# A change to a kernel

A Trainium2 kernel in Tile for eight cores. Each change is traced through the code before it is run; then its result is given, and at the end why.

## The inputs

From the reference program:

~~~python
kernel_name = 'mk_macaron_d1_jaxref_r8_79d78f'
~~~

The reference program's inputs, by name, type and shape, before any split over the cores:

~~~text
L0_attn_x: bfloat16 [8, 512, 128]
L0_attn_w1_w: bfloat16 [128, 128]
L0_attn_w1_b: bfloat16 [128]
L0_attn_v1_w: bfloat16 [128, 128]
L0_attn_v1_b: bfloat16 [128]
L0_attn_w2_w: bfloat16 [128, 128]
L0_attn_w2_b: bfloat16 [128]
L0_attn_conv_w: bfloat16 [128, 1, 3]
L0_attn_A: bfloat16 [64, 64]
L0_attn_Bm: bfloat16 [64, 128]
L0_attn_Cm: bfloat16 [128, 64]
L0_attn_ln1_g: bfloat16 [128]
L0_attn_ln1_b: bfloat16 [128]
L0_attn_ln2_g: bfloat16 [128]
L0_attn_ln2_b: bfloat16 [128]
L0_attn_ff1_w: bfloat16 [256, 128]
L0_attn_ff1_b: bfloat16 [256]
L0_attn_ff2_w: bfloat16 [128, 256]
L0_attn_ff2_b: bfloat16 [128]
L0_ffn_gate_w: bfloat16 [128, 8]
L0_ffn_gate_b: bfloat16 [8]
L0_ffn_w1: bfloat16 [8, 128, 512]
L0_ffn_b1: bfloat16 [8, 512]
L0_ffn_w2: bfloat16 [8, 512, 128]
L0_ffn_b2: bfloat16 [8, 128]
L0_ffn_ws1: bfloat16 [128, 512]
L0_ffn_bs1: bfloat16 [512]
L0_ffn_ws2: bfloat16 [512, 128]
L0_ffn_bs2: bfloat16 [128]
~~~

## The kernel

This version passes the check below.

~~~python
from concourse import bass, mybir
from concourse.kernels.custom_comms.mesh import tile_mesh_allgather_device
BF = mybir.dt.bfloat16
F32 = mybir.dt.float32
ALU = mybir.AluOpType
ACTF = mybir.ActivationFunctionType
ET = mybir.EngineType
EPS = 1e-5
P = 128
S = 512
NE = 8
HB = 4
NG = 4
BIG = 1e30
FOLD = 2
def input_shard_spec():
    return {"L0_attn_x": (("core_a", "core_b", "hbm"), None, None)}
class Buf:
    def __init__(self, pool, shape, dtype=None):
        self.pool, self.shape, self.dtype = pool, shape, dtype
        self.t = None
        self.ops = []
    def __getitem__(self, ix):
        return self.t[ix]
class Pool:
    def __init__(self, slots):
        self.slots = slots
    def find(self, lat):
        best = None
        for s in self.slots:
            t = 0.0
            if s[1] is not None:
                for p in s[1].ops:
                    if p.fin is None:
                        t = None
                        break
                    t = max(t, p.fin + lat)
            if t is not None and (best is None or t < best[0]):
                best = (t, s)
        return best
    def take(self, slot, buf):
        slot[1] = buf
        v, m = slot[0], 1
        for d in buf.shape[1:]:
            m *= d
        if buf.dtype is not None:
            v = v[:].bitcast(buf.dtype)
        v = v[0 : buf.shape[0], 0:m]
        if len(buf.shape) == 3:
            v = v.rearrange("p (a b) -> p a b", a=buf.shape[1])
        return v
class Op:
    __slots__ = ("i", "eng", "fn", "deps", "users", "prio", "bufs", "n", "fin", "by", "share", "xfer", "tag")
class Plan:
    CROSS, SAME = 195.0, 125.0
    SHIFT = {}
    def __init__(self, tc, nc):
        self.tc, self.nc = tc, nc
        self.ops, self.writer, self.readers, self.kept = [], {}, {}, []
        self.eng = {"PE": nc.tensor, "ACT": nc.scalar, "DVE": nc.vector, "POOL": nc.gpsimd, "SP": nc.sync}
        self.cols, self.ones, self.banks = {}, None, []
        self.tag = "load"
        self.free0 = {"PE": 0.0, "ACT": 1314.0, "DVE": 46.0, "POOL": 433.0, "SP": 0.0}
    def key(self, k):
        if isinstance(k, (str, int, Buf)):
            return k
        if isinstance(k, tuple):
            return tuple(self.key(j) for j in k)
        self.kept.append(k)
        return ("#", id(k))
    def op(self, eng, fn, r=(), w=(), prio=50.0, xfer=None):
        r, w = [self.key(j) for j in r], [self.key(j) for j in w]
        o = Op()
        o.i, o.fn, o.prio, o.xfer, o.tag = len(self.ops), fn, prio + self.SHIFT.get(self.tag, 0.0), xfer, self.tag
        o.eng = eng if isinstance(eng, dict) else {eng[0]: eng[1]}
        deps = {}
        for k in r:
            if k in self.writer:
                deps[self.writer[k].i] = self.writer[k]
            self.readers.setdefault(k, []).append(o)
        for k in w:
            for d in self.readers.get(k, ()):
                if d is not o:
                    deps[d.i] = d
            if k in self.writer:
                deps[self.writer[k].i] = self.writer[k]
            self.writer[k] = o
            self.readers[k] = []
        o.deps = list(deps.values())
        o.users, o.fin, o.by, o.bufs = [], None, None, []
        for d in o.deps:
            d.users.append(o)
        o.n = len(o.deps)
        for k in r + w:
            k = k[0] if isinstance(k, tuple) else k
            if isinstance(k, Buf) and k not in o.bufs:
                o.bufs.append(k)
                k.ops.append(o)
        self.ops.append(o)
        return o
    def pe(self, cols, fn, share=1.0, **kw):
        o = self.op(("PE", cols), fn, **kw)
        o.share = share
        return o
    TICK, PHASE, ENTRY = 3413.0, 1943.0, 3150.0
    def pe_rate(self, t):
        k = int((t + self.PHASE) // self.TICK)
        if self.cols.get(k - 1, 0.0) < self.ENTRY:
            return 0.834
        return 0.514 if self.cols.get(k - 2, 0.0) >= self.ENTRY else 0.418
    def pe_count(self, t, cols):
        k = int((t + self.PHASE) // self.TICK)
        self.cols[k] = self.cols.get(k, 0.0) + cols
    def fill(self, t0, t1):
        bank = next((b for b in self.banks if self.bank_free(b, t0)), None)
        if bank is None:
            return t0
        tag, n = Buf(None, None), 0
        while True:
            c = 128 * self.pe_rate(t0) + 2
            if t0 + c > t1:
                break
            if not self.dry:
                self.nc.tensor.matmul(bank[0][:, 0:P], self.ones[:], self.ones[:], start=True, stop=True)
            self.pe_count(t0, 128)
            t0 += c
            n += 1
        if n:
            o = Op()
            o.fin = t0
            tag.ops = [o]
            bank[1] = tag
        return t0
    def bank_free(self, b, t):
        return b[1] is None or all(p.fin is not None and p.fin + self.CROSS <= t for p in b[1].ops)
    def act(self, n, fn, **kw):
        return self.op(("ACT", 55 + 0.833 * n), fn, **kw)
    def dve(self, cost, fn, **kw):
        return self.op(("DVE", cost), fn, **kw)
    def pool(self, cost, fn, **kw):
        return self.op(("POOL", cost), fn, **kw)
    def dma(self, xfer, fn, q="SP", **kw):
        return self.op((q, 379.0 if q == "SP" else 531.0), fn, xfer=xfer, **kw)
    def reset(self):
        self.cols = {}
        for o in self.ops:
            o.n, o.fin, o.by = len(o.deps), None, None
            for b in o.bufs:
                b.t = None
                for slot in b.pool.slots:
                    slot[1] = None
    def emit(self, dry=False):
        self.dry = dry
        self.reset()
        free = dict(self.free0)
        dma_free, sent = 0.0, {"SP": [], "POOL": []}
        ready = [o for o in self.ops if o.n == 0]
        left = len(self.ops)
        while left:
            best, cands = None, []
            for o in ready:
                slot, ok = 0.0, True
                for b in o.bufs:
                    if b.t is None:
                        f = b.pool.find(self.CROSS)
                        if f is None:
                            ok = False
                            break
                        slot = max(slot, f[0])
                if not ok:
                    continue
                pick = None
                for e, c in o.eng.items():
                    st = max(free[e], slot)
                    if o.xfer is not None and len(sent[e]) >= 8:
                        st = max(st, sent[e][-8])
                    for d in o.deps:
                        lat = 0.0 if (d.by == e and e in ("PE", "SP")) else (self.SAME if d.by == e else self.CROSS)
                        st = max(st, d.fin + lat)
                    if e == "PE":
                        c = c * self.pe_rate(st) + 6
                    if pick is None or st + c < pick[0] + pick[2]:
                        pick = (st, e, c)
                for b in o.bufs:
                    for d in b.ops:
                        if d.fin is not None and d.by != pick[1] and d.fin + self.CROSS > pick[0]:
                            pick = (d.fin + self.CROSS, pick[1], pick[2])
                cands.append((pick, o))
                if best is None or pick[0] < best:
                    best = pick[0]
            assert cands, "no instruction can be placed"
            eng = min(cands, key=lambda x: (x[0][0], x[1].prio, x[1].i))[0][1]
            mine = [x for x in cands if x[0][1] == eng]
            key = lambda x: (x[1].prio, x[0][0], x[1].i)
            top = min((x for x in mine if x[0][0] <= best + self.window(x[1], eng)), key=key)
            if top[0][0] > best + 60.0:
                early = [x for x in mine if x is not top and x[0][0] + x[0][2] <= top[0][0] + 30.0]
                if early:
                    top = min(early, key=key)
            (st, e, c), o = top
            if e == "PE":
                if st - free[e] > 80.0 and self.ones is not None:
                    self.fill(max(free[e], 450.0), st - 20.0)
                self.pe_count(st, o.share * o.eng[e])
            o.by, o.fin = e, st + c
            free[e] = st + c
            if o.xfer is not None:
                at = st + c + (650.0 if e == "SP" else 1180.0)
                late = 0.0 if e == "SP" else min(800.0, max(0.0, dma_free + 400.0 - at))
                dma_free = max(dma_free, at) + o.xfer
                o.fin = dma_free + late + 900.0 - self.CROSS
                sent[e].append(o.fin)
            for b in o.bufs:
                if b.t is None:
                    b.t = b.pool.take(b.pool.find(self.CROSS)[1], b)
            if not dry:
                o.fn(self.eng[e], e)
            ready.remove(o)
            left -= 1
            for u in o.users:
                u.n -= 1
                if u.n == 0:
                    ready.append(u)
        self.span = max(o.fin for o in self.ops)
        return self.span
    HOLD = {"PE": 100.0, "ACT": 250.0, "DVE": 150.0, "POOL": 200.0, "SP": 0.0}
    def window(self, o, eng):
        return self.HOLD[eng] if o.prio < 2.0 or 4.0 <= o.prio < 6.0 else 60.0
class K:
    pass
def kernel(tc, ins, outs):
    nc = tc.nc
    k = K()
    with tc.sbuf_pool(name="const", bufs=1) as cp, tc.psum_pool(name="psum", bufs=1) as pp:
        k.tc, k.nc, k.cp = tc, nc, cp
        banks = [[pp.tile([P, S], F32, name=f"bank{i}"), None] for i in range(8)]
        k.banks = banks
        k.h, k.y, k.m = Pool(banks[0:3]), Pool(banks[3:5]), Pool(banks[5:8] + banks[4::-1])
        k.hs = Pool([[cp.tile([P, S], BF, name=f"hs{i}"), None] for i in range(6)])
        k.nt = k.nf = k.nr = k.nm = 0
        pl = k.pl = Plan(tc, nc)
        build(k, ins, outs)
        with tc.manual_schedule(engines={ET.PE, ET.Activation, ET.DVE, ET.Pool, ET.SP}):
            pl.emit()
def sb(k, shape, dtype, name=None):
    k.nt += 1
    return k.cp.tile(shape, dtype, name=f"{name or 't'}_{k.nt}")
def copy_to(out, in_):
    def fn(e, n):
        if n == "ACT":
            e.copy(out() if callable(out) else out, in_() if callable(in_) else in_)
        else:
            e.tensor_copy(out() if callable(out) else out, in_() if callable(in_) else in_)
    return fn
def evac(n, dve):
    return {"ACT": 55 + 0.833 * n, "DVE": dve}
def build(k, ins, outs):
    nc, pl = k.nc, k.pl
    g_ = lambda n: ins["L0_attn_" + n]
    f_ = lambda n: ins["L0_ffn_" + n]
    def load(out, in_, xfer, key, q="SP"):
        pl.dma(xfer, lambda e, n: e.dma_start(out=out, in_=in_), q=q, w=[key], prio=0)
    xa = sb(k, [P, NG, P], BF, "x")
    xg = [xa[:, g] for g in range(NG)]
    xv = g_("x")[0].rearrange("(c p) d -> p c d", p=P)
    gate_r = sb(k, [P, NE], BF, "gate_r")
    gate_b = sb(k, [1, NE], BF, "gate_b")
    bias_r = sb(k, [1, 9, S], BF, "bias_r")
    w1r = sb(k, [P, 9, S], BF, "w1r")
    w1bc = sb(k, [P, 9, S], BF, "w1bc")
    w2 = sb(k, [P, 9, HB, P], BF, "w2")
    w1v = f_("w1")
    w2v = f_("w2").rearrange("e (p b) d -> p e b d", p=P)
    k.w2 = w2
    def load_w1(a, b):
        load(w1r[:, a:b, :], w1v[a:b].rearrange("e d h -> d e h"), 390 * (b - a), ("w1r", a))
        if a >= FOLD:
            load(
                w1bc[:, a:b, :],
                w1v[a:b, 0:1, :].rearrange("e o h -> o e h").broadcast_to([P, b - a, S]),
                390 * (b - a),
                ("w1bc", a),
            )
    def load_w2(a, b):
        load(w2[:, a:b], w2v[:, a:b], 390 * (b - a), ("w2", a))
    A1b = sb(k, [P, P], BF, "A1b")
    b2r = sb(k, [9, P], BF, "b2r")
    Bm = sb(k, [P, P], BF, "Bm")
    Cm = sb(k, [P, P], BF, "Cm")
    zcol = sb(k, [P, 1], F32, "zcol")
    pl.dve(16, lambda e, n: e.memset(zcol[:], 0.0), w=["zcol"], prio=0)
    def zero(t, key, c, pr):
        v = t.bitcast(F32) if t.dtype == BF else t
        def fn(e, n):
            if n == "ACT":
                p0 = t.base_partition() if callable(getattr(t, "base_partition", None)) else 0
                e.copy(v, zcol[p0 : p0 + v.shape[0], :].broadcast_to(list(v.shape)))
            else:
                e.memset(v, 0.0)
        pl.op({"POOL": 20 + 0.86 * c, "DVE": 20 + 1.05 * c, "ACT": 93 + 0.833 * c}, fn, r=["zcol"], w=[key], prio=pr)
    k.zero = zero
    zero(A1b[:], "A", 64, 0.1)
    zero(Bm[64:128, :], "Bm", 64, 0.6)
    zero(Cm[:, 64:128], "Cm", 32, 0.6)
    w1w = sb(k, [P, P], BF, "w1w")
    v1w = sb(k, [P, P], BF, "v1w")
    w2w = sb(k, [P, P], BF, "w2w")
    ff1w = sb(k, [P, 2, P], BF, "ff1w")
    ff2w = sb(k, [P, 2 * P], BF, "ff2w")
    bcs = sb(k, [P, 2, P], BF, "bcs")
    cw = sb(k, [P, 3], BF, "cw")
    cols = sb(k, [P, 4], BF, "cols")
    crow = sb(k, [1, 3, P], BF, "crow")
    brow = sb(k, [P, 6, P], BF, "brow")
    pl.pool(420, lambda e, n: e.memset(brow[:].bitcast(F32), 0.0), w=[("brow", j) for j in (0, 3, 4)], prio=2)
    w1brow = sb(k, [1, P], BF, "w1brow")
    k.bcs = bcs
    def load_bc(i, n, q="POOL"):
        load(bcs[:, i, :], g_(n)[None, :].broadcast_to([P, P]), 182, ("bc", i), q)
    def load_x(a, b):
        load(xa[:, a:b], xv[:, a:b], 182 * (b - a), ("x", a))
    wkey = {8: 8}
    for a in range(0, 8, 2):
        wkey[a] = wkey[a + 1] = a
    k.wkey = wkey
    k.w1k = lambda ex: [(("w1p", ex), i) for i in range(2)] if ex < FOLD else [("w1p", ex)]
    xkey = [("x", 0), ("x", 1), ("x", 1), ("x", 1)]
    load_x(0, 1)
    load_w1(0, 2)
    load(bias_r[:, 0:8, :], f_("b1")[None, :, :], 25, ("bias", 0))
    load_x(1, NG)
    load_w2(0, 2)
    load_w1(2, 4)
    load(w1w[:], g_("w1_w")[:, :], 182, "w1w")
    load_w2(2, 4)
    load(Bm[0:64, :], g_("Bm")[:, :], 91, "Bm")
    load_w1(4, 6)
    load(v1w[:], g_("v1_w")[:, :], 182, "v1w")
    load_w2(4, 6)
    load(Cm[:, 0:64], g_("Cm")[:, :], 91, "Cm")
    load(cw[:], g_("conv_w")[:, 0, :], 56, "cw")
    load_w1(6, 8)
    load(crow[:], g_("conv_w").rearrange("o u j -> u j o"), 200, "crow")
    load_w2(6, 8)
    load(w1r[:, 8, :], f_("ws1")[:, :], 390, ("w1r", 8))
    load(w1bc[:, 8, :], f_("ws1")[0:1, :].broadcast_to([P, S]), 390, ("w1bc", 8))
    load(bias_r[:, 8, :], f_("bs1")[None, :], 3, ("bias", 8))
    load(w2[:, 8], f_("ws2").rearrange("(p b) d -> p b d", p=P), 390, ("w2", 8))
    load(w2w[:], g_("w2_w")[:, :], 182, "w2w")
    load(ff1w[:], g_("ff1_w").rearrange("(b p) d -> p b d", p=P), 364, "ff1w")
    load(ff2w[:], g_("ff2_w")[:, :], 182, "ff2w")
    load(cols[:, 2:3], g_("ln2_g")[:, None], 56, ("cols", 2))
    load(cols[:, 3:4], g_("ln2_b")[:, None], 56, ("cols", 3))
    load(brow[0:1, 4:6, :], g_("ff1_b").rearrange("(u b p) -> u b p", u=1, p=P), 2, ("brow", 4))
    load_bc(0, "w2_b", "SP")
    load_bc(1, "ff2_b", "SP")
    k.neghalf = sb(k, [P, 8], F32, "neghalf")
    pl.dve(20, lambda e, n: e.memset(k.neghalf[:], -0.5), w=["neghalf"], prio=0)
    ones = sb(k, [P, P], BF, "ones")
    pl.dve(141, lambda e, n: e.memset(ones[:], 1.0), w=["ones"], prio=0)
    k.ident = sb(k, [P, P], BF, "ident")
    pl.pool(
        333,
        lambda e, n: e.affine_select(
            out=k.ident[:], in_=ones[:], pattern=[[-1, P]], compare_op=ALU.is_equal, fill=0.0, base=0,
            channel_multiplier=1,
        ),
        r=["ones"], w=["ident"], prio=0,
    )
    warm = sb(k, [P, 1], F32, "warm")
    pl.act(
        47, lambda e, n: e.activation(out=warm[:], in_=k.neghalf[:, 0:1], func=ACTF.Gelu), r=["neghalf"], w=["warm"], prio=0
    )
    pl.ones, pl.banks = ones, k.banks
    NX = 6
    k.xn = [sb(k, [P, P], BF, f"xn{i}") for i in range(NX)]
    k.xn_i = 0
    for i in range(NX):
        pl.pool(30, (lambda t: lambda e, n: e.memset(t[:, 0:1], 1.0))(k.xn[i]), w=[("xn", i)], prio=3)
    k.cbf = [sb(k, [P, P], BF, f"cbf{i}") for i in range(4)]
    k.cb_i = 0
    for i in range(4):
        pl.pool(88, (lambda t: lambda e, n: e.memset(t[:].bitcast(F32), 0.0))(k.cbf[i]), w=[("cbf", i)], prio=3)
    load(gate_r[:], f_("gate_w")[:, :], 56, "gate_r", "POOL")
    load(gate_b[:], f_("gate_b")[None, :], 1, "gate_b", "POOL")
    load(A1b[0:64, 0:64], g_("A")[:, :], 46, "A", "POOL")
    def late(out, in_, xfer, key):
        pl.dma(xfer, lambda e, n: e.dma_start(out=out, in_=in_), q="POOL", r=[k.front], w=[key], prio=8)
    pl.tag = "gate"
    k.gatep = sb(k, [P, NE], BF, "gatep")
    mt = sb(k, [P, P], BF, "mt")
    pl.op({"POOL": 240, "DVE": 100}, copy_to(mt[:], k.ident[:]), r=["ident"], w=["mt"], prio=1)
    pl.op(
        {"POOL": 240, "DVE": 100},
        lambda e, n: e.tensor_scalar(
            out=mt[0:1, :], in0=k.ident[0:1, :], scalar1=1.0, scalar2=None, op0=ALU.subtract),
        r=["ident"], w=["mt"], prio=1,
    )
    gps = Buf(k.m, [P, NE])
    pl.pe(8, lambda e, n: e.matmul(gps[:], mt[:], gate_r[:], start=True, stop=True), r=["mt", "gate_r"], w=[gps], prio=1)
    pl.dve(73, lambda e, n: e.tensor_copy(k.gatep[:], gps[:]), r=[gps], w=["gatep"], prio=1)
    pl.dve(71, lambda e, n: e.tensor_copy(k.gatep[0:1, :], gate_b[:]), r=["gate_b"], w=["gatep"], prio=1)
    xT = [ffn_front(k, xg[g], xkey[g], (0.5, 1.505, 3.3, 3.4)[g]) for g in range(NG)]
    late(cols[:, 0:1], g_("ln1_g")[:, None], 56, ("cols", 0))
    late(cols[:, 1:2], g_("ln1_b")[:, None], 56, ("cols", 1))
    late(w1brow[:], g_("w1_b")[None, :], 1, "w1brow")
    late(brow[0:1, 3, :], g_("v1_b")[None, :], 1, ("brow", 3))
    late(b2r[0:8, :], f_("b2")[:, :], 11, "b2")
    late(b2r[8:9, :], f_("bs2")[None, :], 1, "bs2")
    k.w1p = [sb(k, [P, S], BF, f"w1p{e}") for e in range(9)]
    def fold(ex):
        pl.tag = f"fold{ex}"
        pr = 1.5 + ex * 0.01
        if ex < FOLD:
            for i in range(2):
                c = slice(i * S // 2, (i + 1) * S // 2)
                wps = Buf(k.h, [P, S // 2])
                pl.pe(
                    S // 2,
                    (lambda c, wps: lambda e, n: e.matmul(wps[:], mt[:], w1r[:, ex, c], start=True, stop=True))(c, wps),
                    r=[("w1r", wkey[ex]), "mt"], w=[wps], prio=pr,
                )
                pl.op(
                    evac(S // 2, 330), (lambda c, wps: copy_to(k.w1p[ex][:, c], lambda: wps[:]))(c, wps), r=[wps],
                    w=[(("w1p", ex), i)], prio=pr if ex else 0.4,
                )
                pl.op(
                    {"DVE": 135, "ACT": 306, "POOL": 290},
                    (lambda c: copy_to(k.w1p[ex][0:1, c], bias_r[:, ex, c]))(c),
                    r=[("bias", 0)], w=[(("w1p", ex), i)], prio=pr if ex else 0.4,
                )
            return
        else:
            pl.dve(
                335,
                lambda e, n: e.tensor_tensor(
                    out=k.w1p[ex][:], in0=w1r[:, ex, :], in1=w1bc[:, ex, :], op=ALU.subtract),
                r=[("w1r", wkey[ex]), ("w1bc", wkey[ex])], w=[("w1p", ex)], prio=pr,
            )
        pl.op(
            {"DVE": 202, "POOL": 560},
            lambda e, n: e.tensor_copy(k.w1p[ex][0:1, :], bias_r[:, ex, :]),
            r=[("bias", ex // 8 * 8)], w=[("w1p", ex)], prio=pr,
        )
    for ex in range(9):
        fold(ex)
    pl.tag = "misc"
    k.b2e = sb(k, [P, P], BF, "b2e")
    pl.pool(88, lambda e, n: e.memset(k.b2e[:].bitcast(F32), 0.0), w=["b2e"], prio=3)
    pl.dve(100, lambda e, n: e.tensor_copy(k.b2e[0:9, :], b2r[:]), r=["b2", "bs2"], w=["b2e"], prio=3)
    pl.dve(
        100,
        lambda e, n: e.tensor_scalar(out=k.b2e[0:8, :], in0=b2r[0:8, :], scalar1=2.0, scalar2=None, op0=ALU.mult),
        r=["b2"], w=["b2e"], prio=3,
    )
    k.hnT = sb(k, [P, S + 2], BF, "hnT")
    k.xcT = sb(k, [P, 8 + S], BF, "xcT")
    k.H1 = sb(k, [P, 64 + S + 8], BF, "H1")
    k.H2 = sb(k, [P, 128 + S + 64], BF, "H2")
    k.H3 = sb(k, [P, S], BF, "H3")
    pl.pool(30, lambda e, n: e.memset(k.hnT[:, 0:1], 0.0), w=[("hnT", -1)], prio=9)
    pl.pool(30, lambda e, n: e.memset(k.hnT[:, S + 1 : S + 2], 0.0), w=[("hnT", NG)], prio=9)
    pl.pool(35, lambda e, n: e.memset(k.xcT[:, 0:8], 0.0), w=[("xcT", -1)], prio=9)
    pl.pool(88, lambda e, n: e.memset(k.H1[:, 0:72], 0.0), w=[("H1", -1)], prio=9)
    pl.pool(188, lambda e, n: e.memset(k.H2[:, 0:192], 0.0), w=[("H2", -1)], prio=9)
    rt, x1 = [], []
    for g in range(NG):
        rt.append(router(k, xT[g], (1.515, 1.525, 3.5, 3.55)[g]))
    for g in range(NG):
        x1.append(ffn(k, xg[g], xkey[g], xT[g], rt[g], (3.5, 3.6, 10.0, 11.0)[g], 2.9 + 0.01 * g))
    ssm_prep(k, A1b, Bm, Cm, 3)
    attn_prep(k, w1w, v1w, w2w, ff1w, ff2w, cw, cols, crow, w1brow, brow, mt, 9)
    zb = [attn_ln(k, x1[g], g, 4 + 0.1 * g) for g in range(NG)]
    x3 = [attn(k, x1[g], zb[g], g, 5 + 0.1 * g) for g in range(NG)]
    ov = outs[0].rearrange("b (c p) d -> p b c d", p=P)
    for g in range(NG):
        fr = ffn_front(k, x3[g], x3[g], 5.06 + 0.1 * g)
        r = router(k, fr, 5.07 + 0.1 * g)
        mine = sb(k, [P, P], BF, f"mine{g}")
        ffn(k, x3[g], x3[g], fr, r, 20 + g, 4.9, out=mine)
        every = sb(k, [P, 8, P], BF, f"every{g}")
        def gather(e, n, every=every, mine=mine):
            tile_mesh_allgather_device(
                k.tc, every[:], mine[:], "R p f -> S p R f", replica_groups=[list(range(8))]
            )
        pl.pool(1500, gather, r=[mine], w=[every], prio=30 + g)
        pl.op(
            ("SP", 400.0),
            (lambda every, g: lambda e, n: e.dma_start(out=ov[:, :, g, :], in_=every[:]))(every, g),
            r=[every], w=[("out", g)], prio=30 + g, xfer=730.0,
        )
def ln_stats(k, x, key, prio):
    pl = k.pl
    st = sb(k, [P, 6], F32, "st")
    mv = sb(k, [P, 2], F32, "mv")
    pl.dve(202, lambda e, n: e.bn_stats(out=st[:], in_=x[:]), r=[key], w=[st], prio=prio)
    pl.dve(75, lambda e, n: e.bn_aggr(out=mv[:], in_=st[:]), r=[st], w=[mv], prio=prio)
    return mv
def rsqrt_of(k, mv, pairs, prio):
    pl = k.pl
    m = len(pairs)
    ve = sb(k, [P, m], F32, "ve")
    r = sb(k, [P, m], F32, "rs")
    for i, (mul, add) in enumerate(pairs):
        pl.dve(
            69,
            (lambda i, mul, add: lambda e, n: e.tensor_scalar(
                out=ve[:, i : i + 1], in0=mv[:, 1:2], scalar1=mul, scalar2=add, op0=ALU.mult, op1=ALU.add))(i, mul, add),
            r=[mv], w=[(ve, i)], prio=prio,
        )
    pl.pool(
        345 + 160 * m, lambda e, n: e.tensor_tensor(out=r[:], in0=ve[:], in1=k.neghalf[:, 0:m], op=ALU.pow),
        r=["neghalf"] + [(ve, i) for i in range(m)], w=[r], prio=prio,
    )
    return r
def norm_T(k, x, key, mv, r, out, okey, prio):
    pl = k.pl
    i = k.xn_i % len(k.xn)
    k.xn_i += 1
    xn = k.xn[i]
    pl.dve(
        223 if x.dtype == BF else 256,
        lambda e, n: e.tensor_scalar(
            out=xn[:, 1:P], in0=x[:, 1:P], scalar1=mv[:, 0:1], scalar2=r[:, 0:1], op0=ALU.subtract, op1=ALU.mult),
        r=[key, mv, r], w=[("xn", i)], prio=prio,
    )
    ps = Buf(k.m, [P, P], BF)
    pl.pe(P, lambda e, n: e.transpose(ps[:], xn[:], k.ident[:]), r=[("xn", i), "ident"], w=[ps], prio=prio)
    pl.op(evac(P, 131), copy_to(out, lambda: ps[:]), r=[ps], w=[okey], prio=prio)
def ffn_front(k, x, key, prio):
    k.pl.tag = f"front{k.nf}"
    k.nf += 1
    mv = ln_stats(k, x, key, prio)
    r = rsqrt_of(k, mv, [(1.0, EPS)], prio)
    if prio == 0.5:
        k.front = r
    xT = sb(k, [P, P], BF, "xT")
    norm_T(k, x, key, mv, r, xT[:], xT, prio)
    return xT
def router(k, xT, prio):
    pl = k.pl
    pl.tag = f"router{k.nr}"
    k.nr += 1
    lps = Buf(k.m, [P, NE])
    pl.pe(8, lambda e, n: e.matmul(lps[:], xT[:], k.gatep[:], start=True, stop=True), r=[xT, "gatep"], w=[lps], prio=prio)
    m8 = sb(k, [P, 8], F32, "m8")
    pl.dve(73, lambda e, n: e.max(out=m8[:], in_=lps[:]), r=[lps], w=[m8], prio=prio)
    s = sb(k, [P, 1], F32, "s")
    pl.dve(
        130,
        lambda e, n: e.tensor_scalar(out=s[:], in0=m8[:, 0:1], scalar1=m8[:, 1:2], scalar2=-0.5, op0=ALU.add, op1=ALU.mult),
        r=[m8], w=[s], prio=prio,
    )
    th = sb(k, [P, NE], F32, "th")
    pl.act(115, lambda e, n: e.activation(out=th[:], in_=lps[:], func=ACTF.Tanh, bias=s[:]), r=[lps, s], w=[th], prio=prio)
    pl.dve(14, lambda e, n: e.memset(m8[:, 2:8], BIG), r=[], w=[m8], prio=prio)
    rep = sb(k, [P, NE], F32, "rep")
    pl.dve(
        77, lambda e, n: e.match_replace(out=rep[:], in_to_replace=m8[:], in_values=lps[:], imm_value=-BIG),
        r=[m8, lps], w=[rep], prio=prio,
    )
    q = sb(k, [P, NE], F32, "q")
    pl.dve(
        73, lambda e, n: e.tensor_scalar(out=q[:], in0=rep[:], scalar1=-0.5 * BIG, scalar2=0.25, op0=ALU.is_lt, op1=ALU.mult),
        r=[rep], w=[q], prio=prio,
    )
    comb = sb(k, [P, 9], F32, "comb")
    pl.pool(30, lambda e, n: e.memset(comb[:, 8:9], 1.0), w=[(comb, 8)], prio=prio)
    pl.dve(
        77,
        lambda e, n: e.scalar_tensor_tensor(
            out=comb[:, 0:8], in0=th[:], scalar=1.0, in1=q[:], op0=ALU.add, op1=ALU.mult),
        r=[th, q], w=[comb], prio=prio,
    )
    i = k.cb_i % len(k.cbf)
    k.cb_i += 1
    cbf = k.cbf[i]
    pl.pool(131, lambda e, n: e.tensor_copy(cbf[:, 0:9], comb[:]), r=[comb, (comb, 8)], w=[("cbf", i)], prio=prio)
    cps = Buf(k.m, [P, P], BF)
    pl.pe(P, lambda e, n: e.transpose(cps[:], cbf[:], k.ident[:]), r=[("cbf", i), "ident"], w=[cps], prio=prio)
    combT = sb(k, [P, P], BF, "combT")
    pl.op(evac(P, 131), copy_to(combT[:], lambda: cps[:]), r=[cps], w=[combT], prio=prio)
    return comb, combT
def ffn(k, x, key, xT, rt, prio, prio_acc, out=None):
    pl = k.pl
    comb, combT = rt
    acc = sb(k, [P, P], F32, "acc")
    def step(ex):
        hps = Buf(k.h, [P, HB, P])
        hs = Buf(k.hs, [P, HB, P])
        yps = Buf(k.y, [P, P])
        def up(e, n):
            wv = k.w1p[ex][:].rearrange("d (p b) -> d b p", b=HB)
            for b in range(HB):
                e.matmul(hps[:, b, :], wv[:, b, :], xT[:], start=True, stop=True)
        def down(e, n):
            for b in range(HB):
                e.matmul(yps[:], hs[:, b, :], k.w2[:, ex, b, :], start=(b == 0), stop=(b == HB - 1 and ex < 8))
            if ex == 8:
                e.matmul(yps[:], combT[:], k.b2e[:], start=False, stop=True)
        pl.pe(HB * P, up, r=[xT] + k.w1k(ex), w=[hps], prio=prio + 0.01 * ex)
        pl.act(
            HB * P, lambda e, n: e.activation(out=hs[:], in_=hps[:], func=ACTF.Gelu), r=[hps], w=[hs], prio=prio + 0.01 * ex
        )
        pl.pe(
            HB * P + (P if ex == 8 else 0), down,
            r=[hs, ("w2", k.wkey[ex])] + ([combT, "b2e"] if ex == 8 else []), w=[yps], prio=prio + 0.01 * ex - 0.02,
        )
        if ex < 8:
            pl.dve(
                265,
                lambda e, n: e.scalar_tensor_tensor(
                    out=acc[:], in0=yps[:], scalar=comb[:, ex : ex + 1], in1=(x[:] if ex == 0 else acc[:]),
                    op0=ALU.mult, op1=ALU.add),
                r=[yps, comb] + ([key] if ex == 0 else [acc]), w=[acc], prio=prio_acc,
            )
        else:
            dst = acc if out is None else out
            pl.dve(
                202,
                lambda e, n: e.scalar_tensor_tensor(
                    out=dst[:], in0=yps[:], scalar=0.5, in1=acc[:], op0=ALU.mult, op1=ALU.add),
                r=[yps, acc], w=[dst], prio=prio_acc,
            )
    i = k.nm
    k.nm += 1
    for ex in range(9):
        pl.tag = f"ffn{i}{ex // 3}"
        step(ex)
    return acc
def attn_prep(k, w1w, v1w, w2w, ff1w, ff2w, cw, cols, crow, w1brow, brow, mt, prio):
    pl = k.pl
    pl.tag = "prep"
    cf = sb(k, [P, 7], F32, "cf")
    pl.pool(126, lambda e, n: e.tensor_copy(cf[:, 0:3], cw[:]), r=["cw"], w=["cf3"], prio=prio)
    for i in range(2):
        pl.pool(
            126, (lambda i: lambda e, n: e.tensor_copy(cf[:, 3 + 2 * i : 5 + 2 * i], cols[:, 2 * i : 2 * i + 2]))(i),
            r=[("cols", 2 * i), ("cols", 2 * i + 1)], w=[("cf", i)], prio=prio,
        )
    pl.op(
        {"DVE": 300, "POOL": 900},
        lambda e, n: e.tensor_tensor(
            out=brow[0:1, 0:3, :], in0=crow[:], in1=w1brow[:].rearrange("u (v p) -> u v p", v=1).broadcast_to([1, 3, P]),
            op=ALU.mult),
        r=["crow", "w1brow"], w=[("brow", 0)], prio=prio,
    )
    G = sb(k, [P, 2, P], BF, "G")
    for i in range(2):
        pl.op(
            {"DVE": 200, "POOL": 574},
            (lambda i: lambda e, n: e.tensor_scalar(
                out=G[:, i, :], in0=mt[:], scalar1=cf[:, 3 + 2 * i : 4 + 2 * i], scalar2=None, op0=ALU.mult))(i),
            r=["mt", ("cf", i)], w=[("G", i)], prio=prio,
        )
        pl.op(
            {"POOL": 124, "DVE": 70}, (lambda i: lambda e, n: e.tensor_copy(G[:, i, 0:1], cols[:, 2 * i + 1 : 2 * i + 2]))(i),
            r=[("cols", 2 * i + 1)], w=[("G", i)], prio=prio,
        )
    w1s = sb(k, [P, 3, P], BF, "w1s")
    for j in range(3):
        def scale(e, n, j=j):
            if n == "ACT":
                e.activation(out=w1s[:, j, :], in_=w1w[:], func=ACTF.Copy, scale=cf[:, j : j + 1])
            else:
                e.tensor_scalar(out=w1s[:, j, :], in0=w1w[:], scalar1=cf[:, j : j + 1], scalar2=None, op0=ALU.mult)
        pl.op({"DVE": 200, "ACT": 293}, scale, r=["w1w", "cf3"], w=[("w1s", j)], prio=prio)
    wT = sb(k, [P, 4, P], BF, "wT")
    fT = sb(k, [P, 2, P], BF, "fT")
    k.wqT = sb(k, [P, 4, P], BF, "wqT")
    k.w2fT = sb(k, [P, 5, P], BF, "w2fT")
    def transpose(srcs, keys, dst, dk, pr):
        m = len(srcs)
        ps = Buf(k.m, [P, m, P], BF)
        def fn(e, n):
            for i in range(m):
                e.transpose(ps[:, i, :], srcs[i](), k.ident[:])
        pl.pe(m * P, fn, r=keys + ["ident"], w=[ps], prio=pr)
        pl.op(evac(m * P, 60 + 1.05 * m * P), copy_to(dst, lambda: ps[:]), r=[ps], w=[dk], prio=pr)
    def project(i, src, sk, bias, bk, dst, dk, pr):
        m = src.shape[1]
        ps = Buf(k.m, [P, m, P])
        def fn(e, n):
            e.matmul(ps[:], G[:, i, :], src, start=True, stop=False)
            e.matmul(ps[:], k.ident[:], bias, start=False, stop=True)
        pl.pe(2 * m * P, fn, r=[("G", i), sk, "ident"] + bk, w=[ps], prio=pr)
        pl.op(evac(m * P, 60 + 1.05 * m * P), copy_to(dst, lambda: ps[:]), r=[ps], w=[dk], prio=pr)
    transpose(
        [(lambda j: lambda: w1s[:, j, :])(j) for j in range(3)] + [lambda: v1w[:]],
        [("w1s", j) for j in range(3)] + ["v1w"], wT[:], "wT", prio,
    )
    project(0, wT[:], "wT", brow[:, 0:4, :], [("brow", 0), ("brow", 3)], k.wqT[:], "wq", prio)
    transpose([(lambda b: lambda: ff1w[:, b, :])(b) for b in range(2)], ["ff1w"], fT[:], "fT", prio + 0.1)
    project(1, fT[:], "fT", brow[:, 4:6, :], [("brow", 4)], k.w2fT[:, 1:3, :], ("wf", 1), prio + 0.1)
    transpose([lambda: w2w[:]], ["w2w"], k.w2fT[:, 0:1, :], ("wf", 0), prio + 0.1)
    transpose([(lambda b: lambda: ff2w[:, b * P : (b + 1) * P])(b) for b in range(2)], ["ff2w"], k.w2fT[:, 3:5, :], ("wf", 3), prio + 0.1)
def ssm_prep(k, A1b, Bm, Cm, prio):
    pl = k.pl
    pl.tag = "ssm"
    N = 64
    idf = k.ident[0:64, 0:64]
    D = sb(k, [P, 8, 2, N], F32, "D")
    zt = sb(k, [P, 24, N], BF, "zt")
    for i in range(0, 8, 2):
        k.zero(D[64:128, i : i + 2].rearrange("p a b c -> p (a b c)"), ("Dz", i), 256, prio - 1 if i < 2 else prio)
    for i in range(3):
        k.zero(zt[64:128, 8 * i : 8 * i + 8, :].rearrange("p a b -> p (a b)"), ("zt", i), 256, prio)
    def cp(dst, src, sk, dk, n, dve, eng=None):
        pl.op(eng or evac(n, dve), copy_to(dst, src), r=sk, w=dk, prio=prio)
    flat = lambda t: t.rearrange("k a b -> k (a b)")
    def mm(ps, ix, lhsT, rhs, rk, wk, n):
        pl.pe(
            N * n, lambda e, nm: e.matmul(ps[:, ix], lhsT, rhs, start=True, stop=True), r=rk, w=wk,
            prio=prio,
        )
    PD = {"POOL": 176, "DVE": 85, "ACT": 147}
    PD2 = {"POOL": 240, "DVE": 140, "ACT": 211}
    cp(D[0:64, 0, 0, :], A1b[0:64, 0:64], ["A", ("Dz", 0)], [("D", 0, 0)], N, 102, PD)
    aps = Buf(k.m, [P, P], BF)
    pl.pe(P, lambda e, n: e.transpose(aps[:], A1b[:], k.ident[:]), r=["A", "ident"], w=[aps], prio=prio)
    cp(D[0:64, 0, 1, :], lambda: aps[0:64, 0:64], [aps, ("Dz", 0)], [("D", 0, 1)], N, 130)
    for i in range(7):
        ps = Buf(k.m, [P, 2, N])
        pl.pe(
            580, (lambda i, ps: lambda e, n: e.matmul(ps[:], flat(D[:, i]), D[:, i], start=True, stop=True))(i, ps),
            r=[("D", i, 0), ("D", i, 1), ("Dz", i // 2 * 2)], w=[ps], prio=prio, share=512 / 580,
        )
        def square(e, n, i=i, ps=ps):
            copy_to(D[0:64, i + 1, 0, :], ps[64:128, 0, :])(e, n)
            copy_to(D[0:64, i + 1, 1, :], ps[0:64, 1, :])(e, n)
        pl.op(
            {"ACT": 216, "DVE": 260}, square, r=[ps, ("Dz", (i + 1) // 2 * 2)], w=[("D", i + 1, 0), ("D", i + 1, 1)],
            prio=prio,
        )
    def product(lhsT, rhs, n, rk, dst, dk):
        ps = Buf(k.m, [P, n, N])
        mm(ps, slice(0, n), lhsT, rhs, rk, [ps], n)
        cp(dst, (lambda ps: lambda: ps[0:64])(ps), [ps], [dk], n * N, 60 + 1.05 * n * N)
    X0 = zt[:, 0:4, :]
    cp(X0[0:64, 0, :], idf, ["ident"], [("X", 0, 0)], N, 80, PD)
    cp(X0[0:64, 1:3, :], D[0:64, 0:2, 1, :], [("D", 0, 1), ("D", 1, 1)], [("X", 0, 1)], 2 * N, 140, PD2)
    product(A1b[:], X0[:, 2:3, :], 1, ["A", ("zt", 0), ("X", 0, 1)], X0[0:64, 3:4, :], ("X", 0, 3))
    X1 = zt[:, 4:12, :]
    Q = sb(k, [P, 6, N], BF, "Q")
    k.zero(flat(Q[:]), ("Q", "z"), 192, prio)
    for j, i in ((2, 0), (4, 1), (6, 2)):
        cp(Q[0:64, 2 * i, :], D[0:64, j, 1, :], [("D", j, 1), ("Q", "z")], [("Q", j)], N, 80, PD)
    cp(X1[0:64, 0, :], idf, ["ident"], [("X", 1, 0)], N, 80, PD)
    cp(X1[0:64, 1:3, :], D[0:64, 2:4, 0, :], [("D", 2, 0), ("D", 3, 0)], [("X", 1, 1)], 2 * N, 140, PD2)
    cp(X1[0:64, 4, :], D[0:64, 4, 0, :], [("D", 4, 0)], [("X", 1, 4)], N, 80, PD)
    product(
        flat(Q[:, 0:2, :]), X1[:, 2:3, :], 1, [("Q", 2), ("Q", "z"), ("zt", 0), ("zt", 1), ("X", 1, 1)], X1[0:64, 3:4, :],
        ("X", 1, 3),
    )
    product(
        flat(Q[:, 2:4, :]), X1[:, 1:4, :], 3, [("Q", 4), ("Q", "z"), ("zt", 0), ("zt", 1), ("X", 1, 1), ("X", 1, 3)],
        X1[0:64, 5:8, :], ("X", 1, 5),
    )
    E3 = zt[:, 12:18, :]
    k.zero(E3[0:64, 5, :], ("E3", 5), 32, prio)
    cp(E3[0:64, 0, :], idf, ["ident"], [("E3", 0)], N, 80, PD)
    cp(E3[0:64, 1:3, :], D[0:64, 5:7, 0, :], [("D", 5, 0), ("D", 6, 0)], [("E3", 1)], 2 * N, 140, PD2)
    cp(E3[0:64, 4, :], D[0:64, 7, 0, :], [("D", 7, 0)], [("E3", 4)], N, 80, PD)
    product(flat(Q[:, 4:6, :]), E3[:, 1:2, :], 1, [("Q", 6), ("Q", "z"), ("zt", 1), ("E3", 1)], E3[0:64, 3:4, :], ("E3", 3))
    Bh = sb(k, [P, P], BF, "Bh")
    pl.op(
        {"POOL": 492, "DVE": 100},
        lambda e, n: e.tensor_scalar(out=Bh[:], in0=Bm[:], scalar1=0.5, scalar2=None, op0=ALU.mult),
        r=["Bm"], w=["Bh"], prio=prio,
    )
    l1 = Buf(k.m, [P, 4, N])
    pl.pe(
        S // 2, lambda e, n: e.matmul(l1[:], Bh[:], X0[:], start=True, stop=True),
        r=["Bh", ("zt", 0)] + [("X", 0, j) for j in (0, 1, 3)], w=[l1], prio=prio,
    )
    k.L1 = sb(k, [P, 4, 2, N], BF, "L1")
    cp(k.L1[:, :, 0, :], lambda: l1[:], [l1], [("L1", 0)], S // 2, 330)
    cp(k.L1[:, :, 1, :], k.L1[:, :, 0, :], [("L1", 0)], [("L1", 1)], 0, 0, {"DVE": 150, "POOL": 350, "ACT": 306})
    k.L2 = sb(k, [P, 4, P], BF, "L2")
    l2 = Buf(k.m, [P, 4, P])
    def stack(e, n):
        for i in range(4):
            for j in range(2):
                e.matmul(
                    l2[:, i, N * j : N * j + N], flat(X1[:, 2 * i : 2 * i + 2, :]), k.ident[:, 0:64], start=True, stop=True
                )
    pl.pe(
        S, stack, r=["ident", ("zt", 0), ("zt", 1)] + [("X", 1, j) for j in (0, 1, 3, 4, 5)], w=[l2], prio=prio
    )
    cp(k.L2[:], lambda: l2[:], [l2], ["L2"], S, 600)
    CI = zt[:, 18:22, :].rearrange("p a b -> p (a b)")
    k.zero(CI[0:64, 3 * N :], ("CI", 2), 32, prio)
    cp(CI[0:64, P : 3 * N], idf, ["ident"], [("CI", 1)], N, 80, PD)
    ctp = Buf(k.m, [P, P], BF)
    pl.pe(P, lambda e, n: e.transpose(ctp[:], Cm[:], k.ident[:]), r=["Cm", "ident"], w=[ctp], prio=prio)
    pl.dve(
        131, lambda e, n: e.tensor_scalar(out=CI[0:64, 0:P], in0=ctp[0:64, :], scalar1=0.5, scalar2=None, op0=ALU.mult),
        r=[ctp], w=[("CI", 0)], prio=prio,
    )
    k.L3 = sb(k, [P, 3, 4 * N], BF, "L3")
    CK = [("zt", 2)] + [("CI", j) for j in range(3)]
    for i, ek in ((0, [0, 1]), (1, [1, 3]), (2, [4, 5])):
        l3 = Buf(k.m, [P, 4 * N])
        pl.pe(
            4 * N,
            (lambda i, l3: lambda e, n: e.matmul(l3[:], flat(E3[:, 2 * i : 2 * i + 2, :]), CI, start=True, stop=True))(i, l3),
            r=CK + [("zt", 1)] + [("E3", j) for j in ek], w=[l3], prio=prio,
        )
        cp(k.L3[:, i], (lambda l3: lambda: l3[:])(l3), [l3], [("L3", i)], 4 * N, 330)
def attn_ln(k, x1, g, prio):
    pl = k.pl
    pl.tag = f"ln{g}"
    mv = ln_stats(k, x1, x1, prio)
    r = rsqrt_of(k, mv, [(1.0 + EPS, EPS * EPS)], prio)
    rz = rsqrt_of(k, mv, [(1.0, EPS)], prio + 4)
    norm_T(k, x1, x1, mv, r, k.hnT[:, 1 + P * g : 1 + P * g + P], ("hnT", g), prio)
    zb = sb(k, [P, P], F32, f"zb{g}")
    pl.op(
        {"POOL": 765, "DVE": 260},
        lambda e, n: e.tensor_scalar(
            out=zb[:], in0=x1[:], scalar1=mv[:, 0:1], scalar2=rz[:, 0:1], op0=ALU.subtract, op1=ALU.mult),
        r=[x1, mv, rz], w=[zb], prio=prio + 4,
    )
    pl.pool(
        381, lambda e, n: e.tensor_tensor(out=zb[:], in0=zb[:], in1=k.bcs[:, 0, :], op=ALU.add),
        r=[("bc", 0)], w=[zb], prio=prio + 4,
    )
    return zb
def attn(k, x1, zb, g, prio):
    pl = k.pl
    pl.tag = f"attn{g}a"
    t0 = P * g
    N = P
    def acc_mm(ps, pairs):
        def fn(e, n):
            m = len(pairs)
            for i, (a, b) in enumerate(pairs):
                e.matmul(ps[:], a(), b(), start=(i == 0), stop=(i == m - 1))
        return fn
    def silu2(ps, out, okey, pr):
        th = sb(k, [P, N], F32, "th")
        pl.act(N, lambda e, n: e.activation(out=th[:], in_=ps[:], func=ACTF.Tanh, scale=0.5), r=[ps], w=[th], prio=pr)
        pl.dve(
            202,
            lambda e, n: e.scalar_tensor_tensor(out=out, in0=th[:], scalar=1.0, in1=ps[:], op0=ALU.add, op1=ALU.mult),
            r=[th, ps], w=[okey], prio=pr,
        )
    def stage(ps, H, key, off, sh):
        d = off + t0
        def fn(e, n):
            copy_to(H[0:64, d : d + N], ps[0:64, :])(e, n)
            copy_to(H[64:128, d + sh : d + sh + N], ps[64:128, :])(e, n)
        pl.op({"ACT": 320, "DVE": 396}, fn, r=[ps], w=[(key, g), (key + "b", g)], prio=prio)
    cps = Buf(k.m, [P, N])
    pl.pe(
        3 * N,
        acc_mm(cps, [((lambda j: lambda: k.wqT[:, j, :])(j), (lambda j: lambda: k.hnT[:, t0 + j : t0 + j + N])(j)) for j in range(3)]),
        r=["wq"] + [("hnT", g - 1), ("hnT", g), ("hnT", g + 1)], w=[cps], prio=prio,
    )
    silu2(cps, k.xcT[:, 8 + t0 : 8 + t0 + N], ("xcT", g), prio)
    p1 = Buf(k.m, [P, N])
    pl.pe(
        4 * N,
        acc_mm(p1, [
            ((lambda j: lambda: k.L1[:, j].rearrange("p a b -> p (a b)"))(j),
             (lambda j: lambda: k.xcT[:, 8 + t0 - j : 8 + t0 - j + N])(j)) for j in range(4)]),
        r=[("L1", 0), ("L1", 1), ("xcT", g), ("xcT", g - 1)], w=[p1], prio=prio,
    )
    stage(p1, k.H1, "H1", 64, 4)
    vps = Buf(k.m, [P, N])
    pl.pe(N, acc_mm(vps, [(lambda: k.wqT[:, 3, :], lambda: k.hnT[:, 1 + t0 : 1 + t0 + N])]), r=["wq", ("hnT", g)], w=[vps], prio=prio + 0.05)
    v = sb(k, [P, N], BF, "v")
    silu2(vps, v[:], v, prio + 0.05)
    p2 = Buf(k.m, [P, N])
    pl.pe(
        4 * N,
        acc_mm(p2, [
            ((lambda i: lambda: k.L2[:, i, :])(i),
             (lambda i: lambda: k.H1[:, 64 + t0 - 8 * i : 64 + t0 - 8 * i + N])(i)) for i in range(4)]),
        r=["L2", ("H1", g), ("H1b", g), ("H1", g - 1), ("H1b", g - 1)], w=[p2], prio=prio,
    )
    stage(p2, k.H2, "H2", 128, 32)
    yp = Buf(k.m, [P, N])
    pair = lambda i: lambda: k.H2[:, 128 + t0 - 64 * i : 128 + t0 - 64 * i + N]
    prev = lambda: k.H3[:, t0 - N : t0]
    rk = [("L3", i) for i in range(3 if g else 2)] + [(h, j) for h in ("H2", "H2b") for j in (g - 1, g)]
    rk += [("H3", g - 1)] if g else []
    def carry(c0, c1):
        ops = [((lambda i: lambda: k.L3[:, i, c0:c1])(i), pair(i)) for i in range(2)]
        return ops + ([(lambda: k.L3[:, 2, c0:c1], prev)] if g else [])
    pl.pe((3 if g else 2) * N, acc_mm(yp, carry(0, P)), r=rk, w=[yp], prio=prio)
    if g < NG - 1:
        hp = Buf(k.m, [P, N])
        pl.pe((3 if g else 2) * N, acc_mm(hp, carry(P, 2 * P)), r=rk, w=[hp], prio=prio + 0.05)
        pl.op(evac(N, 198), copy_to(k.H3[:, t0 : t0 + N], lambda: hp[:]), r=[hp], w=[("H3", g)], prio=prio + 0.05)
    gt = sb(k, [P, N], BF, "gt")
    pl.dve(202, lambda e, n: e.tensor_tensor(out=gt[:], in0=yp[:], in1=v[:], op=ALU.mult), r=[yp, v], w=[gt], prio=prio)
    op_ = Buf(k.m, [P, P])
    pl.pe(P, acc_mm(op_, [(lambda: gt[:], lambda: k.w2fT[:, 0, :])]), r=[gt, ("wf", 0)], w=[op_], prio=prio)
    pl.tag = f"attn{g}b"
    x2 = sb(k, [P, P], F32, "x2")
    pl.dve(202, lambda e, n: e.tensor_tensor(out=x2[:], in0=op_[:], in1=zb[:], op=ALU.add), r=[op_, zb], w=[x2], prio=prio)
    mv = ln_stats(k, x2, x2, prio)
    r = rsqrt_of(k, mv, [(1.0, EPS)], prio)
    h2T = sb(k, [P, N], BF, "h2T")
    norm_T(k, x2, x2, mv, r, h2T[:], h2T, prio)
    sres = sb(k, [P, P], F32, "sres")
    pl.pool(381, lambda e, n: e.tensor_tensor(out=sres[:], in0=x1[:], in1=k.bcs[:, 1, :], op=ALU.add), r=[x1, ("bc", 1)], w=[sres], prio=prio + 4)
    pl.pool(381, lambda e, n: e.tensor_tensor(out=sres[:], in0=sres[:], in1=x2[:], op=ALU.add), r=[x2], w=[sres], prio=prio + 0.05)
    fp = Buf(k.m, [P, 2, N])
    def up(e, n):
        for b in range(2):
            e.matmul(fp[:, b, :], k.w2fT[:, 1 + b, :], h2T[:], start=True, stop=True)
    pl.pe(2 * N, up, r=[h2T, ("wf", 1)], w=[fp], prio=prio)
    fh = sb(k, [P, 2, N], BF, "fh")
    pl.act(2 * N, lambda e, n: e.activation(out=fh[:], in_=fp[:], func=ACTF.Gelu), r=[fp], w=[fh], prio=prio)
    f2 = Buf(k.m, [P, P])
    pl.pe(
        2 * N, acc_mm(f2, [((lambda b: lambda: fh[:, b, :])(b), (lambda b: lambda: k.w2fT[:, 3 + b, :])(b)) for b in range(2)]),
        r=[fh, ("wf", 3)], w=[f2], prio=prio,
    )
    x3 = sb(k, [P, P], F32, f"x3_{g}")
    pl.dve(202, lambda e, n: e.tensor_tensor(out=x3[:], in0=f2[:], in1=sres[:], op=ALU.add), r=[f2, sres], w=[x3], prio=prio)
    return x3
~~~

## The check

Each version is built for the chip and then run in the instruction-level simulator with its race detector on. The run must end, and the outputs must be finite and agree with the reference within bounds. A version can fail by a data race, a semaphore race, a deadlock, NaN or inf, wrong values, a read of memory that it has not written, or a refusal by the build. The simulator fills memory that was never written with NaN and refuses most reads of bytes that still belong to an earlier tile. Tile gives a tile its slot at its first write; tiles of one tag take their slots in the order in which the code first writes them, while other ready work may be reordered; a deadlock over slots is found when the kernel is built.

## Change 1, to the kernel above

~~~diff
--- before.py
+++ after.py
@@ -496,21 +496,13 @@
     pl.dve(202, lambda e, n: e.bn_stats(out=st[:], in_=x[:]), r=[key], w=[st], prio=prio)
     pl.dve(75, lambda e, n: e.bn_aggr(out=mv[:], in_=st[:]), r=[st], w=[mv], prio=prio)
     return mv
-def rsqrt_of(k, mv, pairs, prio):
-    pl = k.pl
-    m = len(pairs)
-    ve = sb(k, [P, m], F32, "ve")
-    r = sb(k, [P, m], F32, "rs")
-    for i, (mul, add) in enumerate(pairs):
-        pl.dve(
-            69,
-            (lambda i, mul, add: lambda e, n: e.tensor_scalar(
-                out=ve[:, i : i + 1], in0=mv[:, 1:2], scalar1=mul, scalar2=add, op0=ALU.mult, op1=ALU.add))(i, mul, add),
-            r=[mv], w=[(ve, i)], prio=prio,
-        )
-    pl.pool(
-        345 + 160 * m, lambda e, n: e.tensor_tensor(out=r[:], in0=ve[:], in1=k.neghalf[:, 0:m], op=ALU.pow),
-        r=["neghalf"] + [(ve, i) for i in range(m)], w=[r], prio=prio,
+def rsqrt_of(k, mv, add, prio):
+    r = sb(k, [P, 1], F32, "rs")
+    k.pl.pool(
+        505,
+        lambda e, n: e.tensor_scalar(
+            out=r[:], in0=mv[:, 1:2], scalar1=add, scalar2=-0.5, op0=ALU.add, op1=ALU.pow),
+        r=["neghalf", mv], w=[r], prio=prio,
     )
     return r
 def norm_T(k, x, key, mv, r, out, okey, prio):
@@ -531,7 +523,7 @@
     k.pl.tag = f"front{k.nf}"
     k.nf += 1
     mv = ln_stats(k, x, key, prio)
-    r = rsqrt_of(k, mv, [(1.0, EPS)], prio)
+    r = rsqrt_of(k, mv, EPS, prio)
     if prio == 0.5:
         k.front = r
     xT = sb(k, [P, P], BF, "xT")
@@ -635,8 +627,11 @@
     pl.pool(126, lambda e, n: e.tensor_copy(cf[:, 0:3], cw[:]), r=["cw"], w=["cf3"], prio=prio)
     for i in range(2):
         pl.pool(
-            126, (lambda i: lambda e, n: e.tensor_copy(cf[:, 3 + 2 * i : 5 + 2 * i], cols[:, 2 * i : 2 * i + 2]))(i),
-            r=[("cols", 2 * i), ("cols", 2 * i + 1)], w=[("cf", i)], prio=prio,
+            126,
+            (lambda i: lambda e, n: e.tensor_scalar(
+                out=cf[:, 3 + 2 * i : 4 + 2 * i], in0=cols[:, 2 * i : 2 * i + 1],
+                scalar1=1.0 if i else (1.0 + EPS) ** -0.5, scalar2=None, op0=ALU.mult))(i),
+            r=[("cols", 2 * i)], w=[("cf", i)], prio=prio,
         )
     pl.op(
         {"DVE": 300, "POOL": 900},
@@ -811,8 +806,8 @@
     pl = k.pl
     pl.tag = f"ln{g}"
     mv = ln_stats(k, x1, x1, prio)
-    r = rsqrt_of(k, mv, [(1.0 + EPS, EPS * EPS)], prio)
-    rz = rsqrt_of(k, mv, [(1.0, EPS)], prio + 4)
+    r = rsqrt_of(k, mv, EPS * EPS / (1.0 + EPS), prio)
+    rz = rsqrt_of(k, mv, EPS, prio + 4)
     norm_T(k, x1, x1, mv, r, k.hnT[:, 1 + P * g : 1 + P * g + P], ("hnT", g), prio)
     zb = sb(k, [P, P], F32, f"zb{g}")
     pl.op(
@@ -850,7 +845,7 @@
         def fn(e, n):
             copy_to(H[0:64, d : d + N], ps[0:64, :])(e, n)
             copy_to(H[64:128, d + sh : d + sh + N], ps[64:128, :])(e, n)
-        pl.op({"ACT": 320, "DVE": 396}, fn, r=[ps], w=[(key, g), (key + "b", g)], prio=prio)
+        pl.op({"ACT": 320, "DVE": 396}, fn, r=[ps] + ([(key, -1)] if g == 0 else []), w=[(key, g), (key + "b", g)], prio=prio)
     cps = Buf(k.m, [P, N])
     pl.pe(
         3 * N,
@@ -901,7 +896,7 @@
     x2 = sb(k, [P, P], F32, "x2")
     pl.dve(202, lambda e, n: e.tensor_tensor(out=x2[:], in0=op_[:], in1=zb[:], op=ALU.add), r=[op_, zb], w=[x2], prio=prio)
     mv = ln_stats(k, x2, x2, prio)
-    r = rsqrt_of(k, mv, [(1.0, EPS)], prio)
+    r = rsqrt_of(k, mv, EPS, prio)
     h2T = sb(k, [P, N], BF, "h2T")
     norm_T(k, x2, x2, mv, r, h2T[:], h2T, prio)
     sres = sb(k, [P, P], F32, "sres")
~~~

### Trace

1. Hunks in order.
 - `rsqrt_of`: the `ve` tile, the loop of DVE ops and the Pool `tensor_tensor` pow go. One Pool `tensor_scalar` reads `mv[:, 1:2]` and writes `r` [P,1] F32.
 - `ffn_front`: passes `EPS` in place of the list.
 - `attn_prep`: the two-column copy into `cf[:, 3+2i : 5+2i]` becomes a one-column scaled write of `cf[:, 3+2i]`. The key `("cols", 2i+1)` leaves its read list.
 - `attn_ln`: `r` takes `EPS*EPS/(1+EPS)`, `rz` takes `EPS`.
 - `stage`: for g == 0 the read list gains `(key, -1)`, that is `("H1",-1)` or `("H2",-1)`.
 - `attn`: the second norm passes `EPS`.

2. Is the new Pool instruction legal? Its input is `mv`, F32 in SBUF, written by `bn_aggr`; its output is `r` in SBUF. No PSUM operand reaches Pool. Both scalars are immediates, so no quadrant or scalar dtype question arises. Pool already executes `ALU.pow` in the old `tensor_tensor`, and a Pool `tensor_scalar` with two ops is one of the choices for `zb`. The Trainium skill does not say which ALU ops Pool's `tensor_scalar` form takes. Nothing printed separates pow in that form from pow in the other, which leaves a small doubt.

3. Does the operand order give the right number? op0 is add with scalar1 and op1 is pow with -0.5, so r = (var + add)^-0.5. For `EPS` the old path was (1.0*var + EPS)^-0.5, the same value. The removed `neghalf` operand held -0.5 in every column. Those norms agree.

4. Who orders the new read? The old `ve` op declared `r=[mv]`; the new op declares `["neghalf", mv]` itself. `bn_aggr` has `w=[mv]`, so the Plan places the Pool op after it, and Tile supplies the DVE-to-Pool semaphore from the traced accesses. `norm_T` reads the key `r`, which the new op writes. `neghalf` is still written by its own memset and still read by `warm`; listing it as a read is only an extra edge. `k.front = r` still names a written key, so the `late` loads still follow front 0.

5. attn_ln's `r`: the old value is (var*(1+EPS) + EPS²)^-0.5. The new one is (var + EPS²/(1+EPS))^-0.5, which equals the old times (1+EPS)^0.5. The missing factor (1+EPS)^-0.5 must therefore appear in the consumer of `hnT`. `hnT` is read by the matmuls with `k.wqT[:, j, :]` for j = 0..2 and by `vps` with `k.wqT[:, 3, :]`. All four come from `project(0, ...)`, which uses `G[:, 0, :]`.

6. Is the factor placed on the right entries of G? `G[:, 0, :] = mt * cf[:, 3]`, and cf[:, 3] is now ln1_g * (1+EPS)^-0.5. With mt[p,m] = δ(p,m) - [p=0], column m ≥ 1 of G gives g[m]W[m] - g[0]W[0], both terms scaled. Those multiply xn[:, 1:P], which carries `r`. Column 0 of G is overwritten by `cols[:, 1]`, the bias, and multiplies the constant 1.0 in xn column 0, which does not carry `r`. So gain is scaled once and bias not at all: exactly balanced. For i = 1 the factor is 1.0, matching the second norm, whose `r` uses plain `EPS`. cf is F32, so the factor near 1 - 5e-6 is held before G rounds to bf16.

7. Does anything read cf[:, 4] or cf[:, 6], which are now never written? The readers are `cf[:, 3+2i : 4+2i]` (columns 3 and 5) and `cf[:, j:j+1]` for j = 0, 1, 2 under key `cf3`. The bias column of G comes straight from `cols[:, 2i+1 : 2i+2]` with its own key `("cols", 2i+1)`. The unwritten columns have no reader.

8. Does dropping `("cols", 2i+1)` uncover an unordered read? The scaled write touches only column 2i of `cols`, whose load has key `("cols", 2i)`. The G bias write keeps its own read key, and as a second writer of `("G", i)` it follows the `tensor_scalar`. Covered.

9. `rz` and `zb`: `zb` reads key `rz`, which is its own fresh tile from `sb`, so no slot is shared with `r`. `sb` gives every tile a separate numbered name, and removing `ve` only frees space.

10. `stage` at g = 0. H1: d = 64, so writes go to H1[0:64, 64:192] and H1[64:128, 68:196]. The memset is `k.H1[:, 0:72]`, which overlaps columns 64..71. Formerly no key tied the two; only p2 read `("H1",-1)`. A memset emitted after the stage would have zeroed results. Now the stage must follow the memset. H2: memset 0:192, writes from 128 and from 160, the same overlap and the same edge. Columns 64:68 of the lower half of H1 stay zero as the lag needs.
 At g = 1, d = 192 for H1, clear of the memset; for H2 g = 1 starts at 256, also clear. At g = 3 likewise. Key existence: both memsets are added in `build` before `attn`, so the writer is found. Cycle? The memsets have no prerequisites, so they cannot wait on the stage.

11. The new costs shift every later emission. Could another missing key now bite? Neighbours with partial writes: `xcT` memset 0:8 against writes from 8, disjoint; `hnT` columns 0 and 513 against writes 1..512, disjoint; `brow` memset shares keys 0, 3, 4 with its writers; `comb[:, 8:9]` has its own key, read by the cbf copy; E3, X1 and CI readers list their `zt` keys. H2's shifted half for g spills into g+1's columns, and `rk` lists `("H2b", g-1)`. No overlap without an edge remains among these.

12. Could the shifted order trip `assert cands`? Consumers of `k.m` buffers take no further bank, and `k.m` spans all eight banks; `hps` drains into six `hs` tiles and `yps` into the acc chain. The list order is timing-dependent and cannot be run by hand, but the removed ops held no Buf, so pressure on slots is unchanged in kind.

13. Weighing: no certain fault was found. The algebra balances, every new read has a declared writer, and the added edge closes an overlap. The riskiest new access is the Pool read of `mv[:, 1:2]`, closed by `r=["neghalf", mv]`. The remaining doubt is the pow form on Pool and the altered schedule. The version is expected to pass.

Verdict before the run: it passes the check (chance of passing: 88 in 100).

### Result

The version was refused by the build.

~~~text
AssertionError: tensor_scalar on nc.gpsimd: op0=add and op1=pow must each be one of bypass, add, subtract, mult, max, min, is_equal, is_gt, is_ge, is_le, is_lt, the Pool engine's TENSOR_SCALAR op set (neuron-cc: NCC_IXCG966 "Instruction engine check failed (Pool)"; a bit-vector op pair is a Vector-engine-only form there, NCC_IBIR766). not_equal and the bit-vector ops run on nc.vector.tensor_scalar; divide, pow, mod and abs_max on neither engine's tensor_scalar
~~~

## Why change 1 failed

Another version passed the same check. Against the failing version (the hunks that bear on the fault; 6 others are left out):

~~~diff
--- before.py
+++ after.py
@@ -496,13 +496,21 @@
     pl.dve(202, lambda e, n: e.bn_stats(out=st[:], in_=x[:]), r=[key], w=[st], prio=prio)
     pl.dve(75, lambda e, n: e.bn_aggr(out=mv[:], in_=st[:]), r=[st], w=[mv], prio=prio)
     return mv
-def rsqrt_of(k, mv, add, prio):
-    r = sb(k, [P, 1], F32, "rs")
-    k.pl.pool(
-        505,
-        lambda e, n: e.tensor_scalar(
-            out=r[:], in0=mv[:, 1:2], scalar1=add, scalar2=-0.5, op0=ALU.add, op1=ALU.pow),
-        r=["neghalf", mv], w=[r], prio=prio,
+def rsqrt_of(k, mv, pairs, prio):
+    pl = k.pl
+    m = len(pairs)
+    ve = sb(k, [P, m], F32, "ve")
+    r = sb(k, [P, m], F32, "rs")
+    for i, (mul, add) in enumerate(pairs):
+        pl.dve(
+            69,
+            (lambda i, mul, add: lambda e, n: e.tensor_scalar(
+                out=ve[:, i : i + 1], in0=mv[:, 1:2], scalar1=mul, scalar2=add, op0=ALU.mult, op1=ALU.add))(i, mul, add),
+            r=[mv], w=[(ve, i)], prio=prio,
+        )
+    pl.pool(
+        345 + 160 * m, lambda e, n: e.tensor_tensor(out=r[:], in0=ve[:], in1=k.neghalf[:, 0:m], op=ALU.pow),
+        r=["neghalf"] + [(ve, i) for i in range(m)], w=[r], prio=prio,
     )
     return r
 def norm_T(k, x, key, mv, r, out, okey, prio):
@@ -523,7 +531,7 @@
     k.pl.tag = f"front{k.nf}"
     k.nf += 1
     mv = ln_stats(k, x, key, prio)
-    r = rsqrt_of(k, mv, EPS, prio)
+    r = rsqrt_of(k, mv, [(1.0, EPS)], prio)
     if prio == 0.5:
         k.front = r
     xT = sb(k, [P, P], BF, "xT")
@@ -627,11 +635,8 @@
     pl.pool(126, lambda e, n: e.tensor_copy(cf[:, 0:3], cw[:]), r=["cw"], w=["cf3"], prio=prio)
     for i in range(2):
         pl.pool(
-            126,
-            (lambda i: lambda e, n: e.tensor_scalar(
-                out=cf[:, 3 + 2 * i : 4 + 2 * i], in0=cols[:, 2 * i : 2 * i + 1],
-                scalar1=1.0 if i else (1.0 + EPS) ** -0.5, scalar2=None, op0=ALU.mult))(i),
-            r=[("cols", 2 * i)], w=[("cf", i)], prio=prio,
+            126, (lambda i: lambda e, n: e.tensor_copy(cf[:, 3 + 2 * i : 5 + 2 * i], cols[:, 2 * i : 2 * i + 2]))(i),
+            r=[("cols", 2 * i), ("cols", 2 * i + 1)], w=[("cf", i)], prio=prio,
         )
     pl.op(
         {"DVE": 300, "POOL": 900},
@@ -806,8 +811,8 @@
     pl = k.pl
     pl.tag = f"ln{g}"
     mv = ln_stats(k, x1, x1, prio)
-    r = rsqrt_of(k, mv, EPS * EPS / (1.0 + EPS), prio)
-    rz = rsqrt_of(k, mv, EPS, prio + 4)
+    r = rsqrt_of(k, mv, [(1.0 + EPS, EPS * EPS)], prio)
+    rz = rsqrt_of(k, mv, [(1.0, EPS)], prio + 4)
     norm_T(k, x1, x1, mv, r, k.hnT[:, 1 + P * g : 1 + P * g + P], ("hnT", g), prio)
     zb = sb(k, [P, P], F32, f"zb{g}")
     pl.op(
@@ -896,7 +901,7 @@
     x2 = sb(k, [P, P], F32, "x2")
     pl.dve(202, lambda e, n: e.tensor_tensor(out=x2[:], in0=op_[:], in1=zb[:], op=ALU.add), r=[op_, zb], w=[x2], prio=prio)
     mv = ln_stats(k, x2, x2, prio)
-    r = rsqrt_of(k, mv, EPS, prio)
+    r = rsqrt_of(k, mv, [(1.0, EPS)], prio)
     h2T = sb(k, [P, N], BF, "h2T")
     norm_T(k, x2, x2, mv, r, h2T[:], h2T, prio)
     sres = sb(k, [P, P], F32, "sres")
~~~

The new `rsqrt_of` issues `e.tensor_scalar(out=r[:], in0=mv[:, 1:2], scalar1=add, scalar2=-0.5, op0=ALU.add, op1=ALU.pow)` through `k.pl.pool`, so `e` is `nc.gpsimd`. The builder checks each op of a Pool `tensor_scalar` against a fixed set: bypass, add, subtract, mult, max, min and five comparisons. `ALU.add` is in it; `ALU.pow` is not, so the build stops with the assertion. The message prints exactly this pair and names `nc.gpsimd`. All callers of `rsqrt_of` produce the same pair; which call was built first is not printed, likely a front norm.

The deciding rule comes from the message alone. The message also denies pow to the Vector engine's `tensor_scalar`.

The repair restores the two-step form: a DVE `tensor_scalar` with `op0=ALU.mult, op1=ALU.add` writes `ve`, and Pool runs `tensor_tensor` with `op=ALU.pow` against `k.neghalf[:, 0:m]`. The callers pass pairs again, and the `cf` copy loses the factor `(1.0 + EPS) ** -0.5` that compensated for the changed constant in `attn_ln`. This is a cure: the rejected instruction no longer exists. The same norms in the earlier passing kernel already had this form.

On a chip. The build refuses this version, so no program exists and nothing reaches a chip.

The trace in hindsight. Step 2 reached the right instruction and closed it wrongly: "Nothing printed separates pow in that form from pow in the other". It carried an op allowed in `tensor_tensor` over to `tensor_scalar`, and leaned on `zb`, whose Pool `tensor_scalar` uses only subtract and mult. Two ops being allowed does not make every op allowed.

The printed code gave a hint, not proof: the old kernel kept a `neghalf` tile and spent a second instruction to raise `ve` to a constant power, and no printed `tensor_scalar` used pow. Step 13 then ranked the read of `mv` as the riskiest access, although its ordering was declared, and left the op's legality as residual doubt.

The algebra in steps 3, 5 and 6 recounts correctly, as does the overlap in step 10. Step 10's remark that only p2 formerly read `("H1",-1)` is true of H1; for H2 the readers were the `yp` and `hp` matmuls of g = 0, through `rk`. No second fault was named; the printed hunks do not touch the `stage` edge, and whether one of the 6 left out does is not shown.

To carry over. When a change folds a `tensor_tensor` op into a `tensor_scalar` with an immediate, check the ALU op against the set that form accepts on that engine; pow being accepted by Pool's `tensor_tensor` does not carry over to `tensor_scalar`.
